# A change to a kernel

A Trainium2 kernel in raw Bass. Each change is traced through the code before it is run; then its result is given, and at the end why.

## The inputs

The reference program's inputs, by name, type and shape:

~~~text
x: float32 [2, 1024, 256]
ctx_1024: float32 [2, 77, 256]
g_xattn: float32 [2]
g_ffn: float32 [2]
L0_xattn_W_qkv: float32 [256, 768]
L0_xattn_W_proj: float32 [256, 256]
L0_xattn_b_proj: float32 [256]
L0_ffn_gate_w: float32 [256, 8]
L0_ffn_w1: float32 [8, 256, 1024]
L0_ffn_b1: float32 [8, 1024]
L0_ffn_w2: float32 [8, 1024, 256]
L0_ffn_b2: float32 [8, 256]
L1_xattn_Wq: float32 [256, 256]
L1_xattn_Wkv: float32 [32, 256]
L1_xattn_Wc: float32 [256, 256]
L1_ffn_gate_w: float32 [8, 256]
L1_ffn_w_gate: float32 [8, 256, 352]
L1_ffn_w_up: float32 [8, 256, 352]
L1_ffn_w_down: float32 [8, 352, 256]
L1_ffn_sw_gate: float32 [256, 352]
L1_ffn_sw_up: float32 [256, 352]
L1_ffn_sw_down: float32 [352, 256]
L1_ffn_shared_gate_w: float32 [1, 256]
~~~

## The kernel

This version passes the check below. Parts that the changes do not touch are left out, as marked.

~~~python
from contextlib import ExitStack
import concourse.bass as bass
from concourse import mybir
F32 = mybir.dt.float32
BF16 = mybir.dt.bfloat16
I32 = mybir.dt.int32
U32 = mybir.dt.uint32
ALU = mybir.AluOpType
ACT = mybir.ActivationFunctionType
AX = mybir.AxisListType
P = 128
NB, S, D = 2, 1024, 256
NK = 77
H, HD = 16, 16
T = NB * S
NT = T // P
KC = D // P
G = 512
QT_ = G // P
GB = S // G
HH = H // 2
HK = HH * NK
JT = -(-HK // P)
ROWS = [min(P, HK - P * j) for j in range(JT)]
QK = HK // 2
VW = HD + 1
# ... lines 27 to 33 stand in the diff
NS = (T * TOPK + NE * (P - 1)) // P
NG = NT * TOPK
# ... lines 36 to 38 left out
LATE = 5
YG0 = (NE + LATE) * W0E - NT * TOPK * D
class Chain:
    def __init__(self, eng, sem, base=0, per=0):
        self.eng, self.sem, self.base, self.per, self.n = eng, sem, base, per, 0
    def done(self, ins, after=None):
        self.n += 1
        ins.then_inc(self.sem, 1)
        self.eng.wait_ge(self.sem, self.base * self.per + self.n if self.per else self.n)
        if after:
            after(self.eng)
    def close(self):
        assert self.n == self.per, self.n
# ... lines 52 to 68 left out
def program(nc, x, ctx, g_xattn, g_ffn, wqkv0, wproj0, bproj0, gate0, w1, b1, w2, b2,
            wq1, wkv1, wc1, gate1, wg1, wu1, wd1, swg, swu, swd, sgw, out):
    with ExitStack() as stack:
        def sb(name, shape, dt=F32):
            return stack.enter_context(nc.sbuf_tensor(name, shape, dt))
        def sem(name):
# ... lines 75 to 84 stand in the diff
        ident = sb("ident", [P, P])
        identb = sb("identb", [P, P], BF16)
        TG = sb("TG", [P, 4])
        blockm = sb("blockm", [P, HH])
        maskv = sb("maskv", [P, JT, HH])
        maskc = sb("maskc", [P, JT, HH])
# ... lines 91 to 97 stand in the diff
        onesb = sb("onesb", [24, P], BF16)
        onec = sb("onec", [P, 1])
        small = sb("small", [P, 128])
        arena = sb("arena", [P, 7936])
        PS = stack.enter_context(nc.psum_tensor("PS", [P, 8, 512], F32))
        STAT = small[:, 0:24].rearrange("p (t s) -> p t s", t=QT_)
# ... lines 104 to 114 stand in the diff
        SQ = sb("SQ", [P, NK])
        def cutter(memory):
            at = [0]
            def take(n, dt=F32):
                at[0] += n
                assert at[0] <= memory.shape[1], (at[0], memory.shape)
                view = memory[:, at[0] - n:at[0]]
                return view if dt is F32 else view.bitcast(dt)
            return take
        take = cutter(arena)
# ... lines 125 to 132 left out
        take = cutter(W[:, (NE + LATE) * W0E:])
        KF = take(2 * HK).rearrange("p (f n) -> p f n", f=2)
        KB = take(HK, BF16).rearrange("p (f n) -> p f n", f=2)
# ... lines 136 to 148 left out
        take = cutter(arena)
        GE = NG * NE
# ... lines 151 to 167 stand in the diff
        rg = raw1[0:NE + 1, 5 * D:6 * D]
# ... lines 169 to 178 stand in the diff
        b_rest = take(bw)[0:3 * NE]
        b_high, b_mid = [take(bw // 2, BF16)[0:3 * NE] for _ in range(2)]
# ... lines 181 to 184 left out
        W1a, W1b = W[:, 0:(NE + 1) * WG1], W[:, (NE + 1) * WG1:(NE + 1) * (WG1 + WD1)]
        NW = [NE, NE + 1]
# ... lines 187 to 205 stand in the diff
        def settle(eng):
            eng.sem_inc(U["waits_settled"], 1)
        def after(eng, semaphore, n):
            eng.wait_ge(semaphore, n + 1)
# ... lines 210 to 214 left out
        def first_maxima(L, f, j):
            n = 4 * QT_
            at, tiles = f * JT + j - 2, 2 * JT - 2
# ... lines 218 to 224 stand in the diff
            for L in range(2):
# ... lines 226 to 272 stand in the diff
                for c in range(TOPK):
                    at = 1 + c * T + t * P
                    sp.dma_start(YG[:, t:t + QT_, c],
                                 results[at:at + QT_ * P].rearrange("(t p) d -> p t d", p=P)
                                 ).then_inc(E[L][f"fetched_{(t // QT_) if L else g}"], 16)
        def wait_results(sp, L):
            sp.wait_ge(E[L]["y_stored_0"], 16 * ((NS + 1) // 2))
            sp.wait_ge(E[L]["y_stored_1"], 16 * (NS // 2))
        @block.sync
        def _(sp):
            sp.dma_start(Xt[:, 0:NTB], xtile[:, 0:NTB]).then_inc(U["x_loaded"], 16)
            sp.dma_start(ctx_raw, ctx.rearrange("b k d -> k b d")).then_inc(U["ctx_loaded"], 16)
            sp.dma_start(AW[:, :, 0:3 * D], wqkv0.rearrange("(k p) n -> p k n", p=P)).then_inc(U["attn_w_loaded"], 16)
            sp.dma_start(AW[:, :, 3 * D:], wproj0.rearrange("(k p) n -> p k n", p=P)).then_inc(U["attn_w_loaded"], 16)
# ... lines 287 to 297 stand in the diff
            def load_w2(e):
                sp.dma_start(W0b[:, bass.ds(e * W0E, W0E)].rearrange("p (c n) -> p c n", c=FC0),
                             w2[bass.ds(e, 1)].rearrange("e (c p) n -> p (e c) n", p=P)).then_inc(U["w0_loaded"], 16)
# ... lines 301 to 303 left out
            with sp.Fori(LATE, NE) as e:
                load_w1(e)
            sp.wait_ge(R[0]["totals"], 1)
            with sp.Fori(LATE, NE) as e:
                load_w2(e)
            sp.wait_ge(R[0]["routed"], 1)
            sp.dma_start(rq, wq1.rearrange("(c p) d -> p c d", p=P)).then_inc(U["w1_raw_loaded"], 16)
            sp.dma_start(rc, wc1.rearrange("(c p) d -> p c d", p=P)).then_inc(U["w1_raw_loaded"], 16)
# ... lines 312 to 318 stand in the diff
                sp.dma_start(ga[:, 1], u_.rearrange("(k p) n -> p k n", p=P)).then_inc(U["w1_loaded"], 16)
            def down_weights(e, d_):
# ... lines 321 to 325 left out
            for b in range(NB):
                fetch(sp, 0, b)
                for g in range(GB):
                    sp.wait_ge(E[0][f"fetched_{g}"], (b + 1) * (16 * TOPK))
# ... lines 330 to 334 left out
                down_weights(e, one(wd1, e))
            sp.wait_ge(E[0]["combined"], NT)
# ... lines 337 to 343 stand in the diff
            for t in range(NT):
                sp.wait_ge(E[1]["combined"], t + 1)
                sp.dma_start(otile[:, t], Xt[:, t]).then_inc(U["out_stored"], 16)
            sp.wait_ge(U["out_stored"], 16 * NT)
        def combine(dve, L, own, b, g, arrived):
            dve.wait_ge(E[L][f"fetched_{arrived}"], (1 if L else b + 1) * (16 * TOPK))
            for c in range(TOPK):
                for t in range(b * NTB + g * QT_, b * NTB + (g + 1) * QT_):
                    ins = nc.vector.scalar_tensor_tensor(Xt[:, t], YG[:, t, c], wgt[:, c, t:t + 1], Xt[:, t],
                                                         ALU.mult, ALU.add)
                    if c == TOPK - 1:
# ... lines 355 to 362 stand in the diff
                b, rest, high, mid = bst[:, at:at + n], b_rest[:, 0:n], b_high[:, 0:n], b_mid[:, 0:n]
                own.done(nc.gpsimd.tensor_copy(high, b))
                own.done(nc.gpsimd.tensor_tensor(rest, b, high, ALU.subtract))
                own.done(nc.gpsimd.tensor_copy(mid, rest))
                own.done(nc.gpsimd.tensor_tensor(rest, rest, mid, ALU.subtract))
                own.done(nc.gpsimd.tensor_scalar(b, high, bm[:, 0:1], None, ALU.mult))
                own.done(nc.gpsimd.tensor_scalar(rest, rest, bm[:, 2:3], None, ALU.mult))
                own.done(nc.gpsimd.tensor_tensor(rest, rest, b, ALU.add))
# ... lines 371 to 378 stand in the diff
                own.done(nc.gpsimd.tensor_scalar(VEPS, MV[:, :, 1], EPS, None, ALU.add))
                nc.gpsimd.tensor_tensor(RSTD, VEPS, HALF, ALU.pow).then_inc(a["rstd"], 1)
            own = Chain(pool, a["own_pool"])
            for b in range(NB):
                for g in range(GB):
                    rstd(own, b * (2 * GB) + g + 1)
                if L == 0:
                    after(pool, a["ln_done"], b * (2 * GB) + GB)
                    pool.wait_ge(U["bproj_ready"], 1)
                    for g in range(GB):
                        xg = X[:, tile_at(b, g):tile_at(b, g) + QT_ * D].rearrange("p (t d) -> p t d", t=QT_)
# ... lines 390 to 396 stand in the diff
                        pool.wait_ge(E[0][f"fetched_{g}"], 2 * (16 * TOPK))
                        t0 = NTB + g * QT_
# ... lines 399 to 408 left out
                        ins.then_inc(E[0]["combined"], QT_)
                for g in range(GB):
                    rstd(own, b * (2 * GB) + GB + g + 1)
# ... lines 412 to 422 stand in the diff
            nc.gpsimd.memset(R_u, 1.0).then_inc(r["r_consts"], 1)
            nc.gpsimd.memset(R_1, 1.0).then_inc(r["r_consts"], 1)
# ... lines 425 to 486 stand in the diff
            nc.gpsimd.memset(blockm[:], 1.0)
# ... lines 488 to 494 stand in the diff
            own.done(nc.gpsimd.memset(ident[:], 0.0))
            own.done(nc.gpsimd.affine_select(out=ident[:], in_=ident[:], compare_op=ALU.not_equal, fill=1.0,
                                             base=0, pattern=[[-1, P]], channel_multiplier=1))
            def band(ap, pattern, base, mult, width):
                own.done(nc.gpsimd.affine_select(out=ap, in_=ap, compare_op=ALU.is_ge, fill=0.0, base=base,
                                                 pattern=pattern, channel_multiplier=mult))
                own.done(nc.gpsimd.affine_select(out=ap, in_=ap, compare_op=ALU.is_ge, fill=0.0,
                                                 base=width - 1 - base, pattern=[[-s, n] for s, n in pattern],
                                                 channel_multiplier=-mult))
            band(bm, [[-NE, 3]], 0, 1, NE)
            band(blockm[:], [[-HD, HH]], 0, 1, HD)
            band(maskv[:], [[P, JT], [-NK, HH]], 0, 1, NK)
# ... lines 507 to 514 stand in the diff
            def keep_transposed(b, n):
                after(act, a["x_t"], b * TURNS + n)
                nc.scalar.activation(XNT, PS[:, 0:2], ACT.Copy).then_inc(a["x_t_copied"], 1)
            def keep_maxima(n0):
                after(act, a["mx_t"], n0 + 1)
                nc.scalar.activation(MT, PS[0:H, 0, 0:G // 2].bitcast(BF16), ACT.Copy).then_inc(a["mx_copied"], 1)
            def keep_row(b, g, q):
                after(act, a["x_t"], b * TURNS + GB + g * QT_ + q + 1)
                after(act, a["row_used"], b * NTB + g * QT_ + max(q - 1, 0))
                nc.scalar.activation(RT[:, q % 2], PS[:, 2 + q % 2, 0:D].rearrange("p (k q) -> p k q", k=KC),
                                     ACT.Copy).then_inc(a["x_t_copied"], 1)
            def keep_logits(b, g):
                after(act, a["row_used"], b * NTB + (g + 1) * QT_)
                w = NW[L]
                nc.scalar.activation(LG[:, bass.ds(b * (NTB * w) + g * QT_ * w, QT_ * w)],
                                     PS[:, 6, 0:QT_ * w], ACT.Copy).then_inc(a["logits_copied"], 1)
            with act.Fori(0, NB) as b:
                for g in range(GB):
                    keep_transposed(b, g + 1)
                    after(act, a["q_ready"], b * GB + g + 1)
# ... lines 535 to 541 stand in the diff
                for g in range(GB):
# ... lines 543 to 548 left out
                    for i in range(2 * JT):
                        if g == 1 and R_AT < i <= R_AT + QT_:
                            keep_row(b, 0, i - R_AT - 1)
                        if g + 1 < GB and i == 2:
                            after(act, a["smax"], (n0 + 1) * (4 * QT_))
                            nc.scalar.activation(QB, QF[:, g + 1], ACT.Copy).then_inc(a["qb_copied"], 1)
                        rows = ROWS[i % JT]
                        after(act, a["s_ready"], n0 * (2 * JT) + i + 1)
                        bias = {"bias": KBI[0:rows, i % JT:i % JT + 1]} if L else {}
                        nc.scalar.activation(PR[0:rows, i], PS[0:rows, 4 + i % 2], ACT.Exp, scale=SCALE,
                                             **bias).then_inc(a["exp_done"], 1)
# ... lines 560 to 630 left out
        def dve_attention(dve, L):
            a = A[L]
            nh = 1 if L else 2
# ... lines 634 to 685 left out
            with dve.Fori(0, NB) as b:
# ... lines 687 to 711 left out
                if L:
# ... lines 713 to 720 left out
                    nc.vector.tensor_tensor(maskc[:], maskv[:], CNT[:, :, None].to_broadcast([P, JT, HH]),
                                            ALU.mult).then_inc(a["cnt_bias"], 1)
                    after(dve, a["cnt_bias"], b + 1)
                for f in range(nh):
# ... lines 725 to 728 left out
                    rows = ROWS[JT - 1]
# ... lines 730 to 733 left out
                    nc.vector.tensor_tensor(VF[0:rows, f, 4, :, 0:HD],
                                            PS[0:rows, 5, 0:P].rearrange("p (h d) -> p h d", h=HH),
                                            mask[0:rows, 4, :, None].to_broadcast([rows, HH, HD]),
                                            ALU.mult).then_inc(a["v_built"], 1)
                if L:
                    for i in range(4 * QT_):
                        maximum(b * GB, i)
# ... lines 741 to 748 stand in the diff
                        between = s < QT_ and g + 1 < GB
# ... lines 750 to 752 left out
                        if s < QT_:
# ... lines 754 to 758 left out
                            nc.vector.tensor_tensor(OA[:, s % 2].rearrange("p (h d) -> p h d", h=H), o[:, :, 0:HD],
                                                    RD[s % 2][:, :, None].to_broadcast([P, H, HD]),
                                                    ALU.mult).then_inc(a["o_done"], 1)
# ... lines 762 to 764 left out
                        if s >= 2:
# ... lines 766 to 769 left out
                            nc.vector.scalar_tensor_tensor(xq, PS[:, 1, 0:D], gate, xq, ALU.mult,
                                                           ALU.add).then_inc(a["x_added"], 1)
                        for q in ([s - 3] if s >= 3 else []) + ([QT_ - 1] if s == QT_ + 1 else []):
# ... lines 773 to 775 left out
                            if s == QT_ + 1 and q == QT_ - 1:
                                own.done(last, settle)
# ... lines 778 to 783 stand in the diff
            nc.vector.memset(mark[:, 0:1], 0.0).then_inc(r["router_on"], 1)
# ... lines 785 to 787 left out
            dve.wait_ge(r["r_consts"], 1)
            first = R_c[:, 0:NT]
            for c in range(TOPK):
# ... lines 791 to 797 left out
                nc.vector.tensor_tensor(oh, te(R_i), wide(first), ALU.is_equal).then_inc(r["onehot"], 1)
                dve.wait_ge(r["onehot"], c + 1)
                if c == 0:
                    own.done(nc.vector.scalar_tensor_tensor(te(R_d), oh, -BIG, lg, ALU.mult, ALU.add))
# ... lines 802 to 808 stand in the diff
            own.done(nc.vector.tensor_scalar(ni.bitcast(I32), eg(R_b)[:, :, NG - 1], float(P - 1), None, ALU.add))
            own.done(nc.vector.tensor_scalar(nsh.bitcast(I32), ni.bitcast(I32), P.bit_length() - 1, None,
# ... lines 811 to 824 left out
            ge = R_b.rearrange("p (g e) -> p g e", g=NG)
            own.done(nc.vector.tensor_tensor(ge, PS[:, 4, 0:GE].rearrange("p (g e) -> p g e", g=NG),
# ... lines 827 to 833 stand in the diff
            own.done(nc.vector.reciprocal(R_c[:, 16:16 + NT], R_c[:, 0:NT]))
            own.done(nc.vector.scalar_tensor_tensor(wgt[:, 1], wgt[:, 0], gate, R_c[:, 16:16 + NT], ALU.mult,
                                                    ALU.mult))
            own.done(nc.vector.tensor_scalar(wgt[:, 0], R_c[:, 16:16 + NT], gate, None, ALU.mult))
            if L:
# ... lines 839 to 845 stand in the diff
                    dve.wait_ge(e["yt_ready"], i - 1) if w else dve.wait_ge(e["h_ready"], i * 2 - 2)
                nc.vector.tensor_copy(SEL[:, w, u], selc[:, bass.ds(i, 1)].to_broadcast([3 * NE, P])
                                      ).then_inc(e["sel_down" if w else "sel_up"], 1)
            def multiply(i, u, later=True):
                dve.wait_ge(e["h_act"], i + 1)
                dve.wait_ge(e["h_ready"], i * 2 + 2)
                if later:
                    dve.wait_ge(e["h_t"], i - 1)
                nc.vector.tensor_tensor(FB[L]["H"][:, u, 512:512 + F1], PS[:, 2 * u + 1, 0:F1], FB[L]["H"][:, u, 0:F1],
                                        ALU.mult).then_inc(e["h_mul"], 1)
            def keep_ht(i, u, later=True):
                dve.wait_ge(e["h_t"], i + 1)
                if later:
                    dve.wait_ge(e["yt_ready"], i - 1)
                if L:
                    for c, (_, w) in enumerate(C1):
                        last = nc.vector.tensor_copy(FB[L]["HT"][0:w, u, c], PS[0:w, 4, c * P:(c + 1) * P])
                    last.then_inc(e["ht_copied"], 1)
                else:
                    nc.vector.tensor_copy(FB[L]["HT"][:, u], PS[:, 4:6].rearrange("p b (c q) -> p (b c) q", c=4)
                                          ).then_inc(e["ht_copied"], 1)
            def keep_y(h, u):
                dve.wait_ge(e["yt_ready"], h * 2 + u + 1)
                if shared(h):
                    i = h * 2 + u
                    xt = X[:, bass.ds(i * D, D)]
                    nc.vector.scalar_tensor_tensor(xt, PS[:, 6, 0:D], wgt[:, 2, bass.ds(i, 1)], xt, ALU.mult,
                                                   ALU.add).then_inc(e["y_copied"], 1)
                    return
                if not (isinstance(h, int) and h == lead):
                    dve.wait_ge(e[f"y_stored_{u}"], (h - lead) * 16)
                nc.vector.tensor_copy(FB[L]["Y"][:, u], PS[:, 6, 0:D]).then_inc(e["y_copied"], 1)
            lead, loops = (NT // 2 if L else 0), [0]
            def shared(h):
# ... lines 880 to 885 stand in the diff
                    select(0, i + 1, 1 - u, later=not (isinstance(i, int) and i < 1))
                if not L and not first:
# ... lines 888 to 894 left out
                if u and not isinstance(h, int):
# ... lines 896 to 901 stand in the diff
            keep_ht(n - 1, (n - 1) % 2)
            keep_y((n - 1) // 2, (n - 1) % 2)
        @block.vector
        def _(dve):
            count_from_one(dve, "dve")
            dve_attention(dve, 0)
# ... lines 908 to 919 stand in the diff
        def pe_attention(pe, L):
            a, r = A[L], R[L]
            nh = 1 if L else 2
# ... lines 923 to 1003 left out
            def scores(n0, g, i):
                f, j = i // JT, i % JT
                rows = ROWS[j]
# ... lines 1007 to 1013 left out
            with pe.Fori(0, NB) as b:
# ... lines 1015 to 1098 left out
                for q in range(QT_ + 1):
                    if q < QT_:
                        turn_row(b, 1, q)
# ... lines 1102 to 1111 stand in the diff
            held = [pe.alloc_register(f"expert{u}_{L}") for u in range(2)]
            def look_up(i, u):
                pe.reg_load(held[u], texp[0:1, bass.ds(i - lead, 1)])
            def expert(u, shared):
                return NE if shared else pe.snap(held[u], min_val=0, max_val=NE - 1)
            def turn(h, u):
                i = h * 2 + u
                pe.wait_ge(e[f"xs_loaded_{u}"], h * 16 + 16)
                pe.wait_ge(e["xt_copied"], i)
                for k in range(KC):
                    last = nc.tensor.transpose(PS[:, 7, k * P:(k + 1) * P], FB[L]["XS"][:, u, k * P:(k + 1) * P], ident[:])
                last.then_inc(e["xs_t"], 1)
            def up(i, u, s, ex, later):
                if later:
                    if L:
                        pe.wait_ge(e["h_mul" if s else "h_act"], i - 1)
                    else:
                        pe.wait_ge(e["h_act"], i * 2 + s - 3)
# ... lines 1130 to 1142 left out
            def turn_hidden(i, u):
                pe.wait_ge(e["h_mul"], i + 1) if L else pe.wait_ge(e["h_act"], i * 2 + 2)
                pe.wait_ge(e["ht_copied"], i)
                for c in range(3 if L else FC0):
                    if L:
                        at, w = C1[c]
# ... lines 1149 to 1153 left out
            def down(i, u, ex):
                pe.wait_ge(e["ht_copied"], i + 1)
                pe.wait_ge(e["y_copied"], i)
                nch = 3 if L else FC0
                for c in range(nch):
                    w = C1[c][1] if L else P
                    base = W1b[0:w, bass.ds(ex * WD1 + c * D, D)] if L else W0b[:, bass.ds(ex * W0E + c * D, D)]
# ... lines 1161 to 1165 left out
                last.then_inc(e["yt_ready"], 1)
            def step(h, u):
                i = h * 2 + u
                fixed = isinstance(i, int)
                now = L == 1 and (i < lead if fixed else loops[0] == 0)
                before = L == 1 and (i <= lead if fixed else loops[0] == 0)
# ... lines 1172 to 1177 stand in the diff
                up(i, u, 1, ex, later)
# ... lines 1179 to 1182 left out
                if L and fixed and i == lead - 1:
                    pe.wait_ge(R[1]["routed"], 1)
                if not fixed and loops[0] or not L or fixed and lead - 1 <= i:
                    if not (fixed and i == n - 1):
                        look_up(i + 1, 1 - u)
# ... lines 1188 to 1193 stand in the diff
                pe.wait_ge(U["bias_split"], 1)
                pe.wait_ge(R[0]["routed"], 1)
# ... lines 1196 to 1200 left out
        def _(pe):
            count_from_one(pe, "pe")
            pe.wait_ge(U["ctx_loaded"], 16)
            pe.wait_ge(U["consts_set"], 1)
# ... lines 1205 to 1208 left out
            last.then_inc(U["ctx_t"], 1)
            pe.wait_ge(U["ctx_copied"], 1)
            pe.wait_ge(U["attn_w_loaded"], 32)
# ... lines 1212 to 1249 left out
~~~

## The check

Each version is built for the chip and then run in the instruction-level simulator with its race detector on. The run must end, and the outputs must be finite and agree with the reference within bounds. A version can fail by a data race, a semaphore race, a deadlock, NaN or inf, wrong values, a read of memory that it has not written, or a refusal by the build. The simulator fills memory that was never written with NaN and refuses most reads of bytes that still belong to an earlier tile.

## Change 1, to the kernel above

~~~diff
--- before.py
+++ after.py
@@ -27,7 +27,6 @@
 SCALE = HD ** -0.5
 EPS = 1e-5
 NE, TOPK = 8, 2
-DX = D + 1
 F0, F1 = 1024, 352
 FC0 = F0 // P
 C1 = [(0, 128), (128, 128), (256, 96)]
@@ -75,10 +74,10 @@
             return stack.enter_context(nc.semaphore(name))
         def sems(names, suffix):
             return {k: sem(k + suffix) for k in names.split()}
-        xslots_of = [nc.dram_tensor(f"xslots{L}", [(NS + NT * L) * P, DX], F32).ap() for L in range(2)]
+        rows = nc.dram_tensor("rows", [T, D], F32).ap()
         results = nc.dram_tensor("results", [1 + TOPK * T, D], F32).ap()
         X = sb("X", [P, NT * D])
-        XN = sb("XN", [P, NT * DX])
+        XN = sb("XN", [P, NT * D])
         W = sb("W", [P, 2 * NE * W0E])
         AW = sb("AW", [P, KC, 4 * D])
         CT = sb("CT", [P, KC, NB * NK])
@@ -91,7 +90,7 @@
         b1t = sb("b1t", [3 * NE, F0], BF16)
         b2t = sb("b2t", [3 * NE, D], BF16)
         gwt = sb("gwt", [P, KC, NE + 1])
-        slot = sb("slot", [P, NG], U32)
+        row_of = sb("row_of", [P, 2, NS], U32)
         wgt = sb("wgt", [P, 3, NT])
         texp = sb("texp", [P, NS], I32)
         selc = sb("selc", [3 * NE, NS])
@@ -104,11 +103,12 @@
         MV = small[:, 24:32].rearrange("p (t s) -> p t s", t=QT_)
         RSTD, VEPS, HALF = small[:, 32:36], small[:, 36:40], small[:, 40:44]
         RD = [small[:, 44:60], small[:, 104:120]]
-        YID = small[:, 80:82].bitcast(U32)
+        ROW = small[:, 80:84].bitcast(U32).rearrange("p (w u) -> p w u", w=2)
         mark = small[:, 124:128]
         CNT = small[:, 60:65]
         KBI = small[:, 65:70]
         rmod = small[0:3 * NE, 70:71]
+        pcol = small[:, 71:72]
         prow = small[0:3 * NE, 71:72]
         bm = small[0:3 * NE, 72:75]
         iota77 = sb("iota77", [P, NK])
@@ -151,17 +151,22 @@
         R_M = take(GE).rearrange("p (g e) -> p g e", g=NG)
         R_a, R_b, R_c, R_d = take(GE), take(GE), take(GE), take(320)
         R_u, R_1, R_i, R_rs, R_j = take(P), take(P), take(NT * NE), take(GE), take(NS + 1)
+        R_g = take(NG)
+        R_lo = take(NG * P // 2, BF16).rearrange("p (g q) -> p g q", g=NG)
+        R_hi = take(NG * NS // 2, BF16).rearrange("p (g j) -> p g j", g=NG)
+        R_ht = take(NG * NS, BF16).rearrange("p (g w j) -> p g w j", g=NG, w=2)
+        R_q = take(P)
         FB = []
         for L in range(2):
             take = cutter(W[:, (NE + 1) * (WG1 + WD1):] if L else arena)
             FB.append({
                 "H": take(2 * F0).rearrange("p (u n) -> p u n", u=2),
                 "HT": take(2 * F0).rearrange("p (u c q) -> p u c q", u=2, c=FC0),
-                "XS": take(2 * DX).rearrange("p (u d) -> p u d", u=2),
+                "XS": take(2 * D).rearrange("p (u d) -> p u d", u=2),
                 "XT": take(2 * D).rearrange("p (u k q) -> p u k q", u=2, k=KC),
                 "Y": take(2 * D).rearrange("p (u d) -> p u d", u=2)})
         SEL = AW[0:3 * NE, 0, 0:2 * P].bitcast(BF16).rearrange("p (w u q) -> p w u q", w=2, u=2)
-        raw1 = arena[:, 4 * F0 + 4 * D + 2 * DX:]
+        raw1 = arena[:, 4 * F0 + 6 * D:]
         rq = raw1[:, 0:2 * D].rearrange("p (c d) -> p c d", c=2)
         rc = raw1[:, 2 * D:4 * D].rearrange("p (c d) -> p c d", c=2)
         rkv = raw1[0:2 * HD, 4 * D:5 * D]
@@ -169,10 +174,7 @@
         YG = W[:, YG0:(NE + LATE) * W0E].rearrange("p (t k d) -> p t k d", t=NT, k=TOPK)
         XNt = XN[:, :].rearrange("p (t d) -> p t d", t=NT)
         XNR = XNt[:, NT - QT_:, 0:D]
-        FILLS = 13
-        ZW = NS * DX // FILLS
-        zeros = XN[:, 0:ZW]
-        take = cutter(XN[:, ZW:])
+        take = cutter(XN)
         ctx_raw = take(NB * D)[0:NK].rearrange("p (b d) -> p b d", b=NB)
         bst = take(F0 + D)[0:3 * NE]
         bw = (F0 + D) // 2
@@ -187,19 +189,19 @@
         NTB = S // P
         def tile_at(b, g, q=0):
             return b * (NTB * D) + (g * QT_ + q) * D
-        U = sems("x_loaded ctx_loaded attn_w_loaded bias_loaded gates_loaded gate_w_loaded waits_settled zeros_set rows_zeroed "
-                 "consts_set bias_split own_split ctx_t ctx_copied tanh_done bproj_ready own_pool own_dve w0_loaded "
+        U = sems("x_loaded ctx_loaded attn_w_loaded bias_loaded gates_loaded gate_w_loaded waits_settled "
+                 "consts_set bias_split ctx_t ctx_copied tanh_done bproj_ready own_pool own_dve w0_loaded "
                  "w1_loaded w1_raw_loaded w1_t w1_copied out_stored", "")
         A = [sems("own_dve own_pool rstd ln_done x_t x_t_copied q_ready q_copied stats "
-                  "ctx_rep k_ready k_built kb_copied qb_copied v_ready v_built smax smax_used "
+                  "ctx_rep k_ready k_built qb_copied v_ready v_built smax smax_used "
                   "mx_t mx_copied s_ready exp_done o_ready o_done o_t o_t_copied y_ready x_added xn_kept "
                   "row_used logits_copied "
                   + ("s77 s77_used counted c_ready cnt_bias own_first pool_added" if L else "xb_added"), str(L))
              for L in range(2)]
-        R = [sems("router_on r_consts onehot totals exp_in exp_out routed scattered numbered router_own " + ("shared_stored" if L else ""), str(L))
+        R = [sems("router_on r_consts onehot totals exp_in exp_out routed onehots_set inverse_ready rows_known rows_stored router_own ", str(L))
              for L in range(2)]
         E = [sems("xs_loaded_0 xs_loaded_1 xs_t xt_copied h_ready h_act h_t ht_copied yt_ready "
-                  "y_copied y_stored_0 y_stored_1 fetched_0 fetched_1 row_kept combined " + ("h_mul fetched_2 fetched_3 own" if L else
+                  "y_copied y_stored_0 y_stored_1 fetched_0 fetched_1 gather_row result_row combined " + ("h_mul fetched_2 fetched_3 own" if L else
                                                                         "sel_up sel_down"), str(L))
              for L in range(2)]
         block = stack.enter_context(nc.Block())
@@ -218,7 +220,7 @@
             return range(n * at // tiles, n * (at + 1) // tiles) if L == 0 and at >= 0 else ()
         CREDITS = {
             "pool": "rstd xb_added xn_kept",
-            "act": "x_t_copied q_copied kb_copied qb_copied mx_copied exp_done o_t_copied logits_copied",
+            "act": "x_t_copied q_copied qb_copied mx_copied exp_done o_t_copied logits_copied",
             "dve": "stats ln_done s77_used counted cnt_bias ctx_rep k_built v_built smax_used o_done x_added",
             "pe": "x_t q_ready s77 c_ready k_ready v_ready smax mx_t s_ready o_ready o_t y_ready row_used"}
         def count_from_one(eng, name):
@@ -226,47 +228,17 @@
                 for k in CREDITS[name].split():
                     if k in A[L]:
                         eng.sem_inc(A[L][k], 1)
-        def experts_io(sp, L):
-            e, n, lead, xslots = E[L], NS + (NT if L else 0), (NT // 2 if L else 0), xslots_of[L]
-            def row(h, u, shared):
-                if shared:
-                    return h * (2 * P) + (NS + u) * P
-                return h * (2 * P) + (u - (NT if L else 0)) * P
-            def load(h, u, first=False):
-                shared = at[0] == "shared"
-                if not first:
+        def shared_rows(sp):
+            e = E[1]
+            sp.wait_ge(R[1]["rows_stored"], 16 * NB)
+            def load(h, u):
+                sp.dma_start(FB[1]["XS"][:, u], rows[bass.ds(h * (2 * P) + u * P, P)]).then_inc(e[f"xs_loaded_{u}"], 16)
+            for u in range(2):
+                load(0, u)
+            with sp.Fori(1, NT // 2) as h:
+                for u in range(2):
                     sp.wait_ge(e["xs_t"], h * 2 + u - 1)
-                    if not shared and not (isinstance(h, int) and h == lead):
-                        sp.wait_ge(e["row_kept"], (h - lead) * 2 + u - 1)
-                w = D if shared else DX
-                sp.dma_start(FB[L]["XS"][:, u, 0:w],
-                             xslots[bass.ds(row(h, u, shared), P), 0:w]).then_inc(e[f"xs_loaded_{u}"], 16)
-            at = ["shared" if L else "routed"]
-            if L:
-                sp.wait_ge(R[1]["shared_stored"], 16)
-                sp.wait_ge(R[1]["router_on"], 1)
-            else:
-                sp.wait_ge(R[0]["scattered"], 16 * NG)
-            for u in range(2):
-                load(0, u, first=True)
-            for u in range(2):
-                load(1, u)
-            lo = 2
-            if L:
-                with sp.Fori(2, NT // 2) as h:
-                    for u in range(2):
-                        load(h, u)
-                sp.wait_ge(R[1]["scattered"], 16 * NG)
-                at[0] = "routed"
-                lo = NT // 2 + 2
-                for h in range(NT // 2, lo):
-                    for u in range(2):
-                        load(h, u)
-            with sp.Fori(lo, n // 2) as h:
-                for u in range(2):
                     load(h, u)
-            if n % 2:
-                load(n // 2, 0)
         def fetch(sp, L, b):
             for g in range(GB):
                 t = b * NTB + g * QT_
@@ -287,11 +259,6 @@
             sp.wait_ge(U["x_loaded"], 16)
             sp.dma_start(Xt[:, NTB:], xtile[:, NTB:]).then_inc(U["x_loaded"], 16)
             sp.wait_ge(U["attn_w_loaded"], 32)
-            sp.wait_ge(U["zeros_set"], 1)
-            for L in range(2):
-                z = xslots_of[L][0:NS * P].rearrange("(p r) d -> p (r d)", p=P)
-                for i in range(FILLS):
-                    sp.dma_start(z[:, i * ZW:(i + 1) * ZW], zeros).then_inc(U["rows_zeroed"], 16)
             def load_w1(e):
                 sp.dma_start(W0a[:, bass.ds(e * W0E, W0E)].rearrange("p (k n) -> p k n", k=KC),
                              w1[bass.ds(e, 1)].rearrange("e (k p) n -> p (e k) n", p=P)).then_inc(U["w0_loaded"], 16)
@@ -312,7 +279,6 @@
             sp.dma_start(rkv, wkv1).then_inc(U["w1_raw_loaded"], 16)
             sp.dma_start(rg[0:NE], gate1).then_inc(U["w1_raw_loaded"], 16)
             sp.dma_start(rg[NE:NE + 1], sgw).then_inc(U["w1_raw_loaded"], 16)
-            experts_io(sp, 0)
             def up_weights(e, g_, u_):
                 ga = W1a[:, bass.ds(e * WG1, WG1)].rearrange("p (w k n) -> p w k n", w=2, k=KC)
                 sp.dma_start(ga[:, 0], g_.rearrange("(k p) n -> p k n", p=P)).then_inc(U["w1_loaded"], 16)
@@ -337,7 +303,7 @@
             with sp.Fori(clear, NE) as e:
                 down_weights(e, one(wd1, e))
             down_weights(NE, swd)
-            experts_io(sp, 1)
+            shared_rows(sp)
             wait_results(sp, 1)
             for b in range(NB):
                 fetch(sp, 1, b)
@@ -355,8 +321,7 @@
                         ins.then_inc(E[L]["combined"], 1)
                 if c == 0:
                     own.done(ins)
-        def split_biases(pool):
-            own = Chain(pool, U["own_split"])
+        def split_biases(pool, own):
             pool.wait_ge(U["bias_loaded"], 96)
             for to, at in ((b1t[:, 0:bw], 0), (b1t[:, bw:], bw), (b2t[:], F0)):
                 n = to.shape[1]
@@ -371,8 +336,8 @@
                 own.done(nc.gpsimd.tensor_scalar(mid, mid, bm[:, 1:2], None, ALU.mult))
                 own.done(nc.gpsimd.tensor_tensor(to, rest, mid, ALU.add))
             pool.sem_inc(U["bias_split"], 1)
-        def pool_layer(pool, L):
-            a, r, e, xslots = A[L], R[L], E[L], xslots_of[L]
+        def pool_layer(pool, L, set_up):
+            a, r, e = A[L], R[L], E[L]
             def rstd(own, n):
                 after(pool, a["stats"], n)
                 settle(pool)
@@ -390,7 +355,7 @@
                         nc.gpsimd.tensor_tensor(xg, xg, bproj[:, None, :].to_broadcast([P, QT_, D]),
                                                 ALU.add).then_inc(a["xb_added"], 1)
                     if b == 0:
-                        split_biases(pool)
+                        split_biases(pool, set_up)
                 elif b == 0:
                     added = Chain(pool, a["pool_added"])
                     for g in range(GB):
@@ -412,11 +377,10 @@
                     after(pool, a["ln_done"], b * (2 * GB) + GB + g + 1)
                     if (b, g) != (NB - 1, GB - 1):
                         t = b * NTB + g * QT_
-                        nc.gpsimd.tensor_copy(XNt[:, t:t + QT_, 0:D], XNR).then_inc(a["xn_kept"], 1)
-            if L:
-                after(pool, a["xn_kept"], GB * NB - 1)
-                pool.dma_start(xslots[NS * P:(NS + NT) * P, 0:D].rearrange("(t p) d -> p t d", p=P),
-                               XNt[:, :, 0:D]).then_inc(r["shared_stored"], 16)
+                        nc.gpsimd.tensor_copy(XNt[:, t:t + QT_], XNR).then_inc(a["xn_kept"], 1)
+                after(pool, a["xn_kept"], min((b + 1) * GB, GB * NB - 1))
+                pool.dma_start(rows[b * S:(b + 1) * S].rearrange("(t p) d -> p t d", p=P),
+                               XNt[:, b * NTB:(b + 1) * NTB]).then_inc(r["rows_stored"], 16)
             pool.wait_ge(r["router_on"], 1)
             nc.gpsimd.iota(R_i.rearrange("p (t e) -> p t e", t=NT), pattern=[[0, NT], [1, NE]], base=0,
                            channel_multiplier=0, allow_small_or_imprecise_dtypes=True).then_inc(r["r_consts"], 1)
@@ -425,62 +389,63 @@
             nc.gpsimd.memset(R_rs, 1.0).then_inc(r["r_consts"], 1)
             nc.gpsimd.iota(R_j, pattern=[[1, NS + 1]], base=0, channel_multiplier=0,
                            allow_small_or_imprecise_dtypes=True).then_inc(r["r_consts"], 1)
-            pool.wait_ge(r["r_consts"], 5)
+            nc.gpsimd.iota(R_g, pattern=[[1, NG]], base=1, channel_multiplier=0,
+                           allow_small_or_imprecise_dtypes=True).then_inc(r["r_consts"], 1)
+            nc.gpsimd.iota(R_q, pattern=[[1, P]], base=0, channel_multiplier=0,
+                           allow_small_or_imprecise_dtypes=True).then_inc(r["r_consts"], 1)
+            pool.wait_ge(r["r_consts"], 7)
             nc.gpsimd.affine_select(out=R_u, in_=R_u, compare_op=ALU.is_gt, fill=0.0, base=0,
                                     pattern=[[1, P]], channel_multiplier=-1).then_inc(r["r_consts"], 1)
             rs = R_rs.rearrange("p (e g) -> p e g", e=NE)
             nc.gpsimd.affine_select(out=rs, in_=rs, compare_op=ALU.not_equal, fill=0.0, base=0,
                                     pattern=[[0, NE], [1, NG]], channel_multiplier=0).then_inc(r["r_consts"], 1)
-            def number_rows(c):
-                nc.gpsimd.iota(XNt[:, :, D].bitcast(I32), pattern=[[P, NT]], base=1 + c * T, channel_multiplier=1,
-                               allow_small_or_imprecise_dtypes=True).then_inc(r["numbered"], 1)
-            if L:
-                pool.wait_ge(r["shared_stored"], 16)
-            number_rows(0)
-            pool.wait_ge(r["routed"], 1)
-            for c in range(TOPK):
-                if c:
-                    pool.wait_ge(r["scattered"], 16 * NT)
-                    number_rows(c)
-                pool.wait_ge(r["numbered"], c + 1)
-                for t in range(NT):
-                    g = c * NT + t
-                    pool.indirect_dma_start(xslots[0:NS * P], bass.IndirectOffsetOnAxis(ap=slot[:, g:g + 1], axis=0),
-                                            XNt[:, t], None).then_inc(r["scattered"], 16)
             lead = NT // 2 if L else 0
-            def keep_rows(h, u):
-                pool.wait_ge(e[f"xs_loaded_{u}"], (h + lead) * 16 + 16)
-                if not (isinstance(h, int) and h == 0):
-                    pool.wait_ge(e[f"y_stored_{u}"], h * 16)
+            first = lambda h: isinstance(h, int) and h == 0
+            def fetch_rows(h, u):
+                if not first(h + lead):
+                    pool.wait_ge(e[f"xs_loaded_{u}"], (h + lead) * 16)
+                    pool.wait_ge(e["xs_t"], (h + lead) * 2 + u - 1)
                 settle(pool)
-                nc.gpsimd.tensor_copy(YID[:, u:u + 1], FB[L]["XS"][:, u, D:DX].bitcast(U32)).then_inc(e["row_kept"], 1)
+                nc.gpsimd.tensor_copy(ROW[:, 0, u:u + 1], row_of[:, 0, bass.ds(h * 2 + u, 1)]
+                                      ).then_inc(e["gather_row"], 1)
+                pool.wait_ge(e["gather_row"], h * 2 + u + 1)
+                settle(pool)
+                pool.indirect_dma_start(FB[L]["XS"][:, u], None, rows,
+                                        bass.IndirectOffsetOnAxis(ap=ROW[:, 0, u:u + 1], axis=0)
+                                        ).then_inc(e[f"xs_loaded_{u}"], 16)
             def store(h, u):
-                pool.wait_ge(e["row_kept"], h * 2 + u + 1)
-                pool.wait_ge(e["y_copied"], (h + lead) * 2 + u + 1)
                 if u:
                     pool.wait_ge(e["y_stored_0"], h * 16 + 16)
-                elif not (isinstance(h, int) and h == 0):
+                if not first(h):
                     pool.wait_ge(e["y_stored_1"], h * 16)
                 settle(pool)
-                pool.indirect_dma_start(results, bass.IndirectOffsetOnAxis(ap=YID[:, u:u + 1], axis=0),
+                nc.gpsimd.tensor_copy(ROW[:, 1, u:u + 1], row_of[:, 1, bass.ds(h * 2 + u, 1)]
+                                      ).then_inc(e["result_row"], 1)
+                pool.wait_ge(e["result_row"], h * 2 + u + 1)
+                pool.wait_ge(e["y_copied"], (h + lead) * 2 + u + 1)
+                settle(pool)
+                pool.indirect_dma_start(results, bass.IndirectOffsetOnAxis(ap=ROW[:, 1, u:u + 1], axis=0),
                                         FB[L]["Y"][:, u], None).then_inc(e[f"y_stored_{u}"], 16)
-            keep_rows(0, 0)
-            keep_rows(0, 1)
-            store(0, 0)
-            with pool.Fori(1, NS // 2) as h:
-                keep_rows(h, 0)
-                store(h - 1, 1)
-                keep_rows(h, 1)
-                store(h, 0)
-            for j in range(NS // 2 * 2 - 1, NS):
-                if j + 1 < NS:
-                    keep_rows((j + 1) // 2, (j + 1) % 2)
+            pool.wait_ge(r["rows_known"], 2)
+            pool.wait_ge(r["rows_stored"], 16 * NB)
+            for h in range(2):
+                for u in range(2):
+                    fetch_rows(h, u)
+            for u in range(2):
+                fetch_rows(2, u)
+                store(0, u)
+            with pool.Fori(3, NS // 2) as h:
+                for u in range(2):
+                    fetch_rows(h, u)
+                    store(h - 2, u)
+            if NS % 2:
+                fetch_rows(NS // 2, 0)
+            for j in range(NS // 2 * 2 - 4, NS):
                 store(j // 2, j % 2)
         @block.gpsimd
         def _(pool):
             count_from_one(pool, "pool")
             own = Chain(pool, U["own_pool"])
-            nc.gpsimd.memset(zeros, 0.0).then_inc(U["zeros_set"], 1)
             nc.gpsimd.memset(HALF, -0.5)
             nc.gpsimd.memset(onesb[:], 1.0)
             nc.gpsimd.memset(onec[:], 1.0)
@@ -488,7 +453,7 @@
             nc.gpsimd.memset(maskv[:], 1.0)
             nc.gpsimd.memset(IND, -1.0)
             nc.gpsimd.memset(bm, 1.0)
-            nc.gpsimd.iota(prow, pattern=[[0, 1]], base=0, channel_multiplier=1,
+            nc.gpsimd.iota(pcol, pattern=[[0, 1]], base=0, channel_multiplier=1,
                            allow_small_or_imprecise_dtypes=True)
             nc.gpsimd.iota(iota77[:], pattern=[[1, NK]], base=0, channel_multiplier=0,
                            allow_small_or_imprecise_dtypes=True)
@@ -507,8 +472,8 @@
             for f in range(2):
                 band(IND[:, f], [[1, HK]], f * HH * NK, -NK, NK)
             nc.gpsimd.tensor_copy(identb[:], ident[:]).then_inc(U["consts_set"], 1)
-            pool_layer(pool, 0)
-            pool_layer(pool, 1)
+            pool_layer(pool, 0, own)
+            pool_layer(pool, 1, own)
         def act_attention(act, L):
             a, r = A[L], R[L]
             nh = 1 if L else 2
@@ -535,7 +500,7 @@
                     nc.scalar.activation(QF[:, g], PS[:, q_bank(L, g):q_bank(L, g) + 2], ACT.Copy).then_inc(a["q_copied"], 1)
                     if g == 0:
                         after(act, a["k_built"], b + 1)
-                        nc.scalar.activation(KB[:, 0:nh], KF[:, 0:nh], ACT.Copy).then_inc(a["kb_copied"], 1)
+                        nc.scalar.activation(KB[:, 0:nh], KF[:, 0:nh], ACT.Copy)
                         after(act, a["smax"], b * (GB * 4 * QT_))
                         after(act, a["q_copied"], b * GB + 1)
                         nc.scalar.activation(QB, QF[:, g], ACT.Copy).then_inc(a["qb_copied"], 1)
@@ -741,8 +706,6 @@
                 for g in range(GB):
                     n0 = b * GB + g
                     if g == 1:
-                        if L == 0:
-                            dve.wait_ge(U["rows_zeroed"], 16 * 2 * FILLS)
                         measure(own, b, GB)
                         norm(b, GB)
                     for s in range(QT_ + 2):
@@ -778,6 +741,31 @@
                 measure(own, b, GB + 1)
                 norm(b, GB + 1)
                 own.close()
+        def one_hots(dve, L, part):
+            r, n = R[L], NG // 4
+            g = slice(part * n, (part + 1) * n)
+            high, place = [R_c[:, 144 + NG * i:144 + NG * (i + 1)][:, g] for i in (1, 2)]
+            nc.vector.tensor_tensor(R_lo[:, g], R_q[:, None, :].to_broadcast([P, n, P]),
+                                    place[:, :, None].to_broadcast([P, n, P]), ALU.is_equal)
+            nc.vector.tensor_tensor(R_hi[:, g], R_j[:, None, 0:NS].to_broadcast([P, n, NS]),
+                                    high[:, :, None].to_broadcast([P, n, NS]), ALU.is_equal
+                                    ).then_inc(r["onehots_set"], 1)
+            dve.wait_ge(r["onehots_set"], 2 * part + 1)
+            nc.vector.tensor_tensor(R_ht[:, g, 0], R_hi[:, g], R_g[:, g, None].to_broadcast([P, n, NS]), ALU.mult)
+            nc.vector.tensor_scalar(R_ht[:, g, 1], R_hi[:, g], pcol, None, ALU.mult).then_inc(r["onehots_set"], 1)
+        def know_rows(dve, L, own):
+            r = R[L]
+            dve.wait_ge(r["inverse_ready"], 1)
+            inv = R_a[:, 0:2 * NS].rearrange("p (w j) -> p w j", w=2)
+            res, wrap = R_b[:, 0:NS], R_b[:, NS:2 * NS]
+            own.done(nc.vector.tensor_copy(inv, PS[:, 5, 0:2 * NS].rearrange("p (w j) -> p w j", w=2)))
+            own.done(nc.vector.scalar_tensor_tensor(res, inv[:, 0], float(P), inv[:, 1], ALU.mult, ALU.add))
+            own.done(nc.vector.tensor_scalar(res, res, float(1 - P), 0.0, ALU.add, ALU.max))
+            own.done(nc.vector.tensor_scalar(wrap, res, float(T), -float(T), ALU.is_gt, ALU.mult))
+            own.done(nc.vector.tensor_tensor(wrap, wrap, res, ALU.add))
+            own.done(nc.vector.tensor_scalar(wrap, wrap, -1.0, 0.0, ALU.add, ALU.max))
+            nc.vector.tensor_copy(row_of[:, 0], wrap).then_inc(r["rows_known"], 1)
+            nc.vector.tensor_copy(row_of[:, 1], res).then_inc(r["rows_known"], 1)
         def dve_router(dve, L, own):
             a, r = A[L], R[L]
             after(dve, a["logits_copied"], GB * NB)
@@ -802,7 +790,7 @@
             nc.vector.tensor_tensor(wgt[:, 0], wgt[:, 1], wgt[:, 0], ALU.subtract).then_inc(r["exp_in"], 1)
             eg = lambda ap: ap.rearrange("p (e g) -> p e g", e=NE)
             dve.wait_ge(r["totals"], 1)
-            dve.wait_ge(r["r_consts"], 7)
+            dve.wait_ge(r["r_consts"], 9)
             own.done(nc.vector.tensor_copy(eg(R_a), PS[:, 5, 0:GE].rearrange("p (g e) -> p e g", e=NE)))
             own.done(nc.vector.tensor_tensor_scan(R_b, R_rs, R_a, 0.0, ALU.mult, ALU.add))
             ni, nsh, nf, ends, base = [R_c[:, 48 + 8 * i:56 + 8 * i] for i in range(5)]
@@ -827,7 +815,16 @@
                                              R_a.rearrange("p (e g) -> p g e", e=NE), ALU.add))
             own.done(nc.vector.tensor_tensor(ge, ge, R_M, ALU.mult))
             own.done(nc.vector.tensor_reduce(R_c[:, 144:144 + NG], ge, AX.X, ALU.add))
-            nc.vector.tensor_copy(slot[:], R_c[:, 144:144 + NG]).then_inc(r["routed"], 1)
+            slot, high, place = [R_c[:, 144 + NG * i:144 + NG * (i + 1)] for i in range(3)]
+            own.done(nc.vector.tensor_copy(high.bitcast(I32), slot))
+            own.done(nc.vector.tensor_scalar(place.bitcast(I32), high.bitcast(I32), P.bit_length() - 1, None,
+                                             ALU.arith_shift_right))
+            own.done(nc.vector.tensor_copy(high, place.bitcast(I32)))
+            nc.vector.scalar_tensor_tensor(place, high, -float(P), slot, ALU.mult, ALU.add).then_inc(r["routed"], 1)
+            dve.wait_ge(r["routed"], 1)
+            if L == 0:
+                for part in range(4):
+                    one_hots(dve, 0, part)
             dve.wait_ge(r["exp_out"], 2 if L else 1)
             gate = TG[:, 2 + L:3 + L]
             own.done(nc.vector.tensor_scalar(R_c[:, 0:NT], wgt[:, 0], 1.0, None, ALU.add))
@@ -839,7 +836,7 @@
                 own.done(nc.vector.tensor_scalar(R_c[:, 0:NT], wgt[:, 2], 1.0, None, ALU.add))
                 own.done(nc.vector.reciprocal(R_c[:, 16:16 + NT], R_c[:, 0:NT]))
                 own.done(nc.vector.tensor_scalar(wgt[:, 2], R_c[:, 16:16 + NT], gate, None, ALU.mult))
-        def dve_experts(dve, L):
+        def dve_experts(dve, L, rows_own):
             e, n = E[L], NS + (NT if L else 0)
             def select(w, i, u, later=True):
                 if later:
@@ -880,6 +877,11 @@
                 return h < lead if isinstance(h, int) else L == 1 and loops[0] == 0
             def step(h, u):
                 i = h * 2 + u
+                if L and isinstance(i, int):
+                    if i < 4:
+                        one_hots(dve, 1, i)
+                    if i == NT - 2:
+                        know_rows(dve, 1, rows_own)
                 first, last = (isinstance(i, int) and i == k for k in (0, n - 1))
                 hp, up = (h, 0) if u else (h - 1, 1)
                 if not L and not last:
@@ -896,6 +898,7 @@
                     loops[0] += 1
             if not L:
                 select(0, 0, 0, later=False)
+                know_rows(dve, 0, rows_own)
             over_tiles(dve, L, step)
             if not L:
                 select(1, n - 1, (n - 1) % 2)
@@ -908,12 +911,14 @@
             own = Chain(dve, U["own_dve"])
             own.done(nc.vector.scalar_tensor_tensor(rmod, bm[:, 1:2], -float(NE), prow, ALU.mult, ALU.add))
             own.done(nc.vector.scalar_tensor_tensor(rmod, bm[:, 2:3], -2.0 * NE, rmod, ALU.mult, ALU.add))
-            dve_router(dve, 0, Chain(dve, R[0]["router_own"]))
-            dve_experts(dve, 0)
+            own = Chain(dve, R[0]["router_own"])
+            dve_router(dve, 0, own)
+            dve_experts(dve, 0, own)
             dve.wait_ge(U["w1_copied"], 1)
             dve_attention(dve, 1)
-            dve_router(dve, 1, Chain(dve, R[1]["router_own"]))
-            dve_experts(dve, 1)
+            own = Chain(dve, R[1]["router_own"])
+            dve_router(dve, 1, own)
+            dve_experts(dve, 1, own)
             own = Chain(dve, E[1]["own"])
             for j in range(NB * GB):
                 combine(dve, 1, own, j // GB, j % GB, j)
@@ -1102,10 +1107,18 @@
                     if q:
                         route(b, 1, q - 1)
             pe.wait_ge(r["onehot"], TOPK)
-            pe.wait_ge(r["r_consts"], 7)
+            pe.wait_ge(r["r_consts"], 9)
             nc.tensor.matmul(PS[:, 4, 0:GE], R_u, R_M.rearrange("p g e -> p (g e)"), start=True, stop=True)
             nc.tensor.matmul(PS[:, 5, 0:GE], R_1, R_M.rearrange("p g e -> p (g e)"), start=True,
                              stop=True).then_inc(r["totals"], 1)
+        def invert(pe, L):
+            r = R[L]
+            for part in range(4):
+                pe.wait_ge(r["onehots_set"], 2 * part + 2)
+                for g in range(part * NG // 4, (part + 1) * NG // 4):
+                    last = nc.tensor.matmul(PS[:, 5, 0:2 * NS], R_lo[:, g], R_ht[:, g].rearrange("p w j -> p (w j)"),
+                                            start=g == 0, stop=g == NG - 1)
+            last.then_inc(r["inverse_ready"], 1)
         def pe_experts(pe, L):
             e, n, lead = E[L], NS + (NT if L else 0), (NT if L else 0)
             hw = F1 if L else 512
@@ -1172,6 +1185,8 @@
                 ex = expert(u, now)
                 pe.wait_ge(e["xt_copied"], i + 1)
                 later = not (fixed and i < 2)
+                if L and fixed and i == NT - 2:
+                    invert(pe, 1)
                 up(i, u, 0, ex, later)
                 if not (fixed and i == 0):
                     turn_hidden(i - 1, 1 - u)
@@ -1188,6 +1203,8 @@
                 if not fixed and u == 1:
                     loops[0] += 1
             loops = [0]
+            if not L:
+                invert(pe, 0)
             pe.wait_ge(U["w1_loaded"] if L else U["w0_loaded"], 16 * (4 * (NE + 1) if L else 2 * NE))
             turn(0, 0)
             if not L:
~~~

### Trace

1. Hunks in order.
 - DX goes. `xslots_of` becomes one `rows` [T, D] in DRAM. XN shrinks to NT*D.
 - `slot` becomes `row_of` [P,2,NS]. YID becomes `ROW` in small 80:84. `pcol` shares column 71 with `prow`.
 - The arena gains `R_g, R_lo, R_hi, R_ht, R_q`. XS loses a column per slot. raw1 moves to `arena[:, 4 * F0 + 6 * D:]`. The zeros block goes.
 - Semaphores: zeros_set, rows_zeroed, own_split, kb_copied, scattered, numbered, shared_stored and row_kept go; onehots_set, inverse_ready, rows_known, rows_stored, gather_row and result_row come.
 - SP: `experts_io` becomes `shared_rows`, layer 1 only.
 - Pool: stores rows per b, emits two more iotas, gathers by index.
 - ACT: the KB copy loses its increment.
 - DVE: `one_hots` and `know_rows` appear; `routed` moves to the `place` instruction.
 - PE: `invert` accumulates in bank 5.

2. Sizes. NT=16, NG=32, NE=8, GE=256, and NS=(4096+1016)//128=39. The router cutter over the arena, in fp32 columns: R_M 0–256, R_a 256–512, R_b 512–768, R_c 768–1024, R_d 1024–1344, R_u to 1472, R_1 to 1600, R_i to 1728, R_rs to 1984, R_j (40) to 2024, R_g to 2056, R_lo (2048) to 4104, R_hi (624) to 4728, R_ht (1248) to 5976, R_q (128) to 6104. The total is under 7936, so the assert passes. R_ht holds 2496 bf16 = 32*2*39, so the rearrange fits.

3. FB[0] lies over the same arena: H 0–2048, HT to 4096, XS to 4608, XT to 5120, Y to 5632. raw1 begins at 5632: rq 5632–6144, rc 6144–6656, rkv to 6912, rg to 7168. The router's old buffers ended at 2024, far below raw1. The new ones do not: rq covers R_ht 5632–5976 and all of R_q 5976–6104. The question is what orders rq's load against them in layer 0.

4. The writer of rq is SP: `sp.wait_ge(R[0]["routed"], 1)`, followed directly by `sp.dma_start(rq, wq1.rearrange(...))`. The diff does not touch these lines. Before them SP waits only on `totals` and earlier counts; nothing concerns onehots_set or inverse_ready.

5. Where `routed` now fires: `nc.vector.scalar_tensor_tensor(place, high, -float(P), slot, ...).then_inc(r["routed"], 1)`. After that DVE does `dve.wait_ge(r["routed"], 1)` and, for L == 0, `for part in range(4): one_hots(dve, 0, part)`. Each part reads R_q in `R_lo[:, g], R_q[:, None, :].to_broadcast(...)` and writes `R_ht[:, g, 0]` and `R_ht[:, g, 1]`. So when `routed` reaches 1, SP issues the load over 5632–6144 and DVE begins four parts that read 5976–6104.
 By hand: n=8. Part 0 takes groups 0–7 and reads R_q; parts 1–3 read it again. R_ht group g begins at 4728+39g, so 5632 falls within group 23 (5625–5664); part 2's last group and all of part 3 (groups 24–31, 5664–5976) lie under rq. PE reads these in `invert` after onehots_set 6 and 8. Neither DVE nor PE waits on `w1_raw_loaded` before that in the printed lines, and such a wait would not save R_q's contents anyway.

6. Could SP be held late by something else? Its earlier waits are only lower bounds on its start; none orders it after one_hots. The DMA covers all 128 partitions, since `rq` is `raw1[:, 0:2*D]`. The Trainium skill's page on the architecture says engines run in parallel and synchronize only through semaphores. The pair is therefore unordered: DMA write against DVE read of R_q, DMA write against DVE write of R_ht, and DMA write against PE read of R_ht. Values would also suffer: R_q replaced by weights gives empty one-hots. The race comes with it.

7. Does any earlier fault come first? Layer 0's attention runs before this. XN's cutter now starts at 0: ctx_raw 0–512, bst 512–1792. The first xn_kept copy writes XNt[0:4], 0–1024, on Pool after `split_biases(pool, set_up)`, whose every step is completed through own.done; ctx_raw was transposed on PE before attention could produce the ln_done count that this copy waits for. This closes. `rows` for b=0 waits xn_kept 2, and for b=1 waits 3 plus the last ln_done; XNR is the last tiles in place, so all 16 are covered.

8. The removed kb_copied: KB is copied on ACT ahead of the QB copy, which increments qb_copied. ScalarE queues are strict FIFO by the Trainium skill's page on PSUM, but PE's wait for KB is among lines left out. It does not decide here.

9. The arithmetic of `know_rows`: g runs from 1, so res = 128g+p−127 = (g−1)*128+p+1, and an empty slot gives −127, clipped to 0. wrap subtracts T when res > 2048, then 1, clipped at 0. Gather rows are 0..2047 and result rows 0..4096; in bounds. R_c slices end at 240 of 256. bf16 holds 0..127 exactly.

10. Bank 5 in `invert`: totals in bank 5 are copied to R_a before one_hots, and onehots_set follows, so the overwrite is ordered. The matmul width 78 fits a bank. Pool's count: r_consts is seven plus two affine_selects, 9, matching both waits.

11. Gather slots: fetch_rows(1, 0) in layer 0 waits xs_loaded_0 ≥ 16 and xs_t ≥ 1, so slot 0 has been transposed before refill. In layer 1, h=0 with lead 8 waits 128 and xs_t ≥ 15; SP's eight loads give 128. ROW is rewritten only after the previous DMA on that slot has completed. These close.

12. Weighing: the build shows no refusal, and nothing printed fails before layer 0's router. There the rq load, released by `routed`, is unordered against R_q and R_ht on every schedule. Wrong values would be a later consequence; the detector should meet the overlap first. The forecast is a data race in the arena.

Verdict before the run: it fails with a data race (chance of passing: 4 in 100).

### Result

The version failed with a data race.

~~~text
RaceCondition: Single-core race (core 0)
READ(arena) without proper synchronization with prior op WRITE(arena) that updates w1_raw_loaded to 16, but this READ only waited on w1_raw_loaded >= 0. The prior op is SDMA packets on HWDGE queue of SP (qSPDynamicHW) engines 0,1,2,3,4,5,6,7,8,9,10,11,12,13,14,15 (#21 on engine 0).
Prior Instruction I-124 :  SP DMACopy wait:S[routed0]>=1 out=[dt.float32@arena_set+5632:[[7936, 128], [256, 2], [1, 256]]] in=[dt.float32@in_L1_xattn_Wq_dram_set:[[256, 128], [32768, 2], [1, 256]]] queue=qSPDynamicHW mode=Copy oob_is_err=True cce_op=AluOpType.bypass single_packet=False ant_dge_precooked=True  update:S[w1_raw_loaded]+=16
Current Instruction I-2253 : DVE TensorTensor wait:S[routed0]>=1 out=[dt.bfloat16@arena_set+4112:[[15872, 128], [1, 1024]]] in=[dt.float32@arena_set+5976:[[7936, 128], [0, 8], [1, 128]], dt.float32@arena_set+976:[[7936, 128], [1, 8], [0, 128]]] op=AluOpType.is_equal 
~~~

## Trying a fix

Steps 4 to 6 found this fault. In the message, prior I-124 is SP's load of `rq` at arena 5632, released by `routed0`>=1; current I-2253 is part 2's `R_lo` compare, reading `R_q` at 5976. SP must wait for `inverse_ready`, which follows the DVE and PE reads alike.

~~~diff
--- before.py
+++ after.py
@@ -274,5 +274,5 @@
             with sp.Fori(LATE, NE) as e:
                 load_w2(e)
-            sp.wait_ge(R[0]["routed"], 1)
+            sp.wait_ge(R[0]["inverse_ready"], 1)
             sp.dma_start(rq, wq1.rearrange("(c p) d -> p c d", p=P)).then_inc(U["w1_raw_loaded"], 16)
             sp.dma_start(rc, wc1.rearrange("(c p) d -> p c d", p=P)).then_inc(U["w1_raw_loaded"], 16)
~~~

`inverse_ready` rises on the last inversion matmul, issued after PE has waited for `onehots_set` 8, so every use of `R_q` and `R_ht` precedes the load; `routed` is implied. No space or count changes. A deadlock would need PE to wait for `w1_raw_loaded` before `invert(pe, 0)`, which is unlikely, since DVE takes up `w1_copied` only after the experts. The greater risk is a second race in the gathers or in layer 1 that this one hid. Chance of passing: 78 in 100.

The patched version stopped with an error in the simulator.

~~~text
RuntimeError: Attempt to update semaphore #232 xs_loaded_01 in software dma but it must start at 0 and instead its value is 128
~~~

### A second try, on top of the first

The first fault is gone: the race on `R_q` no longer stops the run, and one that it hid now shows. The message says that a software DMA may first update `xs_loaded_01`, that is `E[1]["xs_loaded_0"]`, only while it is 0. `shared_rows` issues eight loads per slot from SP, h from 0 to 7, each adding 16: 8 * 16 = 128. Pool's first gather of layer 1, `fetch_rows(0, 0)`, then raises the same semaphore. The change set this off by splitting the former SP stream between SP and Pool; `xs_loaded_1` has the same slip. The SP loads need their own semaphore per slot, since both slots can be in flight. PE must wait on it for the shared tiles and count gathers from `NT // 2`, and Pool must wait for its 128 before its first gather.

~~~diff
--- before.py
+++ after.py
@@ -202,5 +202,5 @@
              for L in range(2)]
         E = [sems("xs_loaded_0 xs_loaded_1 xs_t xt_copied h_ready h_act h_t ht_copied yt_ready "
-                  "y_copied y_stored_0 y_stored_1 fetched_0 fetched_1 gather_row result_row combined " + ("h_mul fetched_2 fetched_3 own" if L else
+                  "y_copied y_stored_0 y_stored_1 fetched_0 fetched_1 gather_row result_row combined " + ("h_mul fetched_2 fetched_3 own shared_loaded_0 shared_loaded_1" if L else
                                                                         "sel_up sel_down"), str(L))
              for L in range(2)]
@@ -233,5 +233,5 @@
             sp.wait_ge(R[1]["rows_stored"], 16 * NB)
             def load(h, u):
-                sp.dma_start(FB[1]["XS"][:, u], rows[bass.ds(h * (2 * P) + u * P, P)]).then_inc(e[f"xs_loaded_{u}"], 16)
+                sp.dma_start(FB[1]["XS"][:, u], rows[bass.ds(h * (2 * P) + u * P, P)]).then_inc(e[f"shared_loaded_{u}"], 16)
             for u in range(2):
                 load(0, u)
@@ -403,6 +403,9 @@
             first = lambda h: isinstance(h, int) and h == 0
             def fetch_rows(h, u):
+                if not first(h):
+                    pool.wait_ge(e[f"xs_loaded_{u}"], h * 16)
+                elif L:
+                    pool.wait_ge(e[f"shared_loaded_{u}"], lead * 16)
                 if not first(h + lead):
-                    pool.wait_ge(e[f"xs_loaded_{u}"], (h + lead) * 16)
                     pool.wait_ge(e["xs_t"], (h + lead) * 2 + u - 1)
                 settle(pool)
@@ -1130,5 +1133,8 @@
             def turn(h, u):
                 i = h * 2 + u
-                pe.wait_ge(e[f"xs_loaded_{u}"], h * 16 + 16)
+                if L == 1 and (h < lead // 2 if isinstance(h, int) else loops[0] == 0):
+                    pe.wait_ge(e[f"shared_loaded_{u}"], h * 16 + 16)
+                else:
+                    pe.wait_ge(e[f"xs_loaded_{u}"], (h - lead // 2) * 16 + 16)
                 pe.wait_ge(e["xt_copied"], i)
                 for k in range(KC):
~~~

Each layer-1 gather semaphore now starts at 0 and is raised by Pool alone. The 128 and the unchanged `xs_t` waits still order slot reuse. Two semaphores are added: with `xs_loaded_01` at 232 and 21 names in `E[1]`, the last becomes likely 254, within 256. The patch also assumes that the left-out calls of `turn` in the first loop stay below h = 8, which the fixed step at `NT - 2` supports. A later race in layer 1 remains possible. Chance of passing: 72 in 100.

The patched version passed the check.

The run confirms both repairs together; the patched version was not run on a chip. They cure both faults. The SP loads give up their start at `routed`, overlapping the one-hots. The first try's "part 2's" is false: `arena_set+4112` in bf16 is column 2056, part 0. Nor need Pool wait for 128: `xs_t` ≥ 15 + u already implies it. The predicate in `turn` was a guess at left-out calls. Neither hunk of `turn` and `fetch_rows` was tested alone.

## Why change 1 failed

A DMA's write and a read of the same bytes by an engine that did not issue the DMA must be ordered by a semaphore wait, directly or through a chain of waits. The simulator's race detector enforces it, and the Trainium skill's architecture page calls unsynced concurrent access to the same memory a real hazard. A chip could therefore build one-hots from `wq1` values (not run).

In the passing kernel the same wait was safe: the router's scratch ended at column 2024, far below `raw1`.

The second fault falls under another rule: a semaphore that a software DMA updates must be 0 at that first update. The simulator refuses anything else, and the Trainium skill's DMA page asks for a dedicated semaphore that is 0 at first DMA use. Before the change, SP issued all loads of XS in both layers, so no Pool DMA updated these counts.

The trace in hindsight. The forecast of a data race was right. Step 5 decided it: it set the new firing point of `routed` beside the unchanged SP wait, with R_q inside rq.

Step 11 closed too early. Its count of 128 and its order of slot reuse hold, but that 128 is the value from which Pool's first gather of layer 1 may not start. The race hid this until the first try.

Step 8 rested on left-out PE lines. The patched version passes without `kb_copied`, so the check bears out dropping it; which wait protects KB stays unseen. The R_ht overlaps and the empty one-hots are likely but were not run separately; the repaired wait covers both overlaps.

To carry over. When a change adds scratch to a shared arena and work after a semaphore's firing point, recompute which later loads land on the new columns and whether the waits releasing them still follow the last read and write of those columns. When it moves part of a DMA stream to Pool, give the software DMAs a semaphore that still stands at 0 at their first update.
